# A change to a kernel

A Trainium2 kernel in raw Bass. Each change is traced through the code before it is run; then its result is given, and at the end why.

## The inputs

From the reference program:

~~~python
kernel_name = 'mk_gnn_ffn_d4_gnn_r16_bab3b4'
~~~

The reference program's inputs, by name, type and shape:

~~~text
x: float32 [625, 512]
src: int32 [20000]
dst: int32 [20000]
edge_attr_4: float32 [20000, 4]
edge_attr_8: float32 [20000, 8]
L0_gnn_W1: float32 [512, 512]
L0_gnn_b1: float32 [512]
L0_gnn_W2: float32 [512, 512]
L0_gnn_b2: float32 [512]
L0_ffn_Ws: float32 [512, 8]
L0_ffn_bs: float32 [8]
L0_ffn_W1: float32 [8, 512, 128]
L0_ffn_b1: float32 [8, 128]
L0_ffn_W2: float32 [8, 128, 512]
L0_ffn_b2: float32 [8, 512]
L1_gnn_W_up0: float32 [128, 128]
L1_gnn_W_up1: float32 [128, 128]
L1_gnn_W_mlp1: float32 [8, 64]
L1_gnn_W_mlp2: float32 [64, 64]
L1_gnn_W_mlp3: float32 [64, 64]
L1_gnn_W_mlp4: float32 [64, 512]
L1_gnn_W_out0: float32 [256, 128]
L1_gnn_W_out1: float32 [256, 128]
L1_ffn_W1: float32 [128, 512]
L1_ffn_b1: float32 [128]
L1_ffn_W2: float32 [128, 128]
L1_ffn_b2: float32 [128]
L1_ffn_W3: float32 [512, 128]
L1_ffn_b3: float32 [512]
L2_gnn_W: float32 [512, 1024]
L2_gnn_b: float32 [512]
L2_ffn_W_ih: float32 [4, 2048, 512]
L2_ffn_W_hh: float32 [4, 2048, 512]
L2_ffn_b_ih: float32 [4, 2048]
L2_ffn_b_hh: float32 [4, 2048]
L2_ffn_W_sel: float32 [4, 1536]
L2_ffn_b_sel: float32 [4]
L3_gnn_W_l: float32 [512, 512]
L3_gnn_b_l: float32 [512]
L3_gnn_W_r: float32 [512, 512]
L3_gnn_gamma: float32 [512]
L3_gnn_beta: float32 [512]
L3_ffn_w_q: float32 [512, 512]
L3_ffn_keys: float32 [8, 256, 2, 32]
L3_ffn_weight_down_embed: float32 [4096, 512]
L3_ffn_weight_up_embed: float32 [4096, 512]
~~~

## The kernel

This version passes the check below. Parts that the changes do not touch are left out, as marked.

~~~python
from contextlib import ExitStack
import numpy as np
import concourse.bass as bass
from concourse import mybir
F32 = mybir.dt.float32
F16 = mybir.dt.float16
BF16 = mybir.dt.bfloat16
I32 = mybir.dt.int32
U32 = mybir.dt.uint32
ALU = mybir.AluOpType
ACT = mybir.ActivationFunctionType
X_AXIS = mybir.AxisListType.X
ds = bass.ds
N = 625
D = 512
NT, TN = 5, 125
KC = D // 128
# ... lines 18 to 40 left out
def new_semaphore(nc, name):
    sem = nc.alloc_semaphore(name)
    LIVE.append(sem)
    return sem
# ... lines 45 to 50 left out
    def link(ins):
        count[0] += 1
        ins.then_inc(sem, 1)
        eng.wait_ge(sem, count[0])
# ... lines 55 to 59 left out
        def _(sp):
            for dst, src in pairs:
                sp.dma_start(dst, src).then_inc(loaded, 16)
            sp.wait_ge(loaded, 16 * len(pairs))
# ... lines 64 to 67 left out
        def _(sp):
            for dst, src in pairs:
                sp.dma_start(dst, src).then_inc(loaded, 16)
# ... lines 71 to 75 left out
        def _(sp):
            sp.wait_ge(loaded, total)
    LIVE.append(loaded)
def stage_constants(nc, x_in, x, ident, ones, iota):
    loaded = new_semaphore(nc, "x_loaded")
    made = new_semaphore(nc, "constants_made")
    with nc.Block() as block:
        @block.sync
        def _(sp):
            sp.dma_start(x[:], x_in.rearrange("(i p) d -> p i d", p=TN)).then_inc(loaded, 16)
            sp.wait_ge(loaded, 16)
# ... lines 87 to 95 left out
def stage_graph(nc, src_in, dst_in, dst_rows_in, iota, ident, ones, src_i, dst_f, adj, count, dis, rcount, bounds, more):
    RING = UT
    SETS = 3
    with ExitStack() as ctx:
        def sb(name, shape, dt):
            return ctx.enter_context(nc.sbuf_tensor(name, shape, dt))
# ... lines 102 to 130 left out
        step = new_semaphore(nc, "graph_dve_step")
# ... lines 132 to 146 left out
                def _(g):
                    nc.gpsimd.iota(unit_i[:], pattern=[[1, 1]], base=0, channel_multiplier=1).then_inc(unit_made, 1)
# ... lines 149 to 246 left out
def stage_layernorm(nc, tag, ident, x, xn, xt=None, chunk=None, tiles=NT):
    chunk = chunk or (lambda c: slice(c * 128, (c + 1) * 128))
    with ExitStack() as ctx:
# ... lines 250 to 255 left out
        ps = [ctx.enter_context(nc.psum_tensor(f"{tag}_ps{b}", [128, BANK], F32)) for b in range(2)]
        step = new_semaphore(nc, tag + "_step")
# ... lines 258 to 262 left out
        with nc.Block() as block:
            @block.vector
            def _(v):
                link = linker(v, step)
                for i in range(tiles):
                    last = nc.vector.bn_stats(stats[:, i, :], x[:, i, :])
                link(last)
                for i in range(tiles):
                    last = nc.vector.bn_aggr(mv[:, i, :], stats[:, i, :])
# ... lines 272 to 279 left out
            def _(a):
                a.wait_ge(var_ready, 1)
                nc.scalar.activation(root[:], var[:], ACT.Sqrt).then_inc(rooted, 1)
                if xt is not None:
                    for i in range(tiles):
                        a.wait_ge(turned, i + 1)
                        nc.scalar.copy(xt[:, :, i * TN:(i + 1) * TN], ps[i % 2][:, 0:KC * TN].rearrange("p (c n) -> p c n", c=KC)).then_inc(moved, 1)
# ... lines 287 to 296 left out
def stage_aggregate(nc, tag, src, adj, out_t):
    with ExitStack() as ctx:
        ps = [ctx.enter_context(nc.psum_tensor(f"{tag}_ps{b}", [128, BANK], F32)) for b in range(4)]
        summed = new_semaphore(nc, tag + "_summed")
# ... lines 301 to 304 left out
            def _(pe):
                for k, (c, at, n) in enumerate(jobs):
                    if k >= 4:
                        pe.wait_ge(moved, k - 3)
                    for s in range(NT):
                        m = nc.tensor.matmul(ps[k % 4][:, 0:n], src[:, s, c * 128:(c + 1) * 128], adj[:, s, at:at + n], start=(s == 0), stop=(s == NT - 1))
                    m.then_inc(summed, 1)
            @block.scalar
            def _(a):
                for k, (c, at, n) in enumerate(jobs):
                    a.wait_ge(summed, k + 1)
                    nc.scalar.copy(out_t[:, c, at:at + n], ps[k % 4][:, 0:n]).then_inc(moved, 1)
# ... lines 317 to 320 left out
        def _(v):
            for i in range(NT):
                nc.vector.tensor_scalar(out[:, i, :], x[:, i, :], col[:, i:i + 1], None, ALU.mult).then_inc(done, 1)
            v.wait_ge(done, NT)
def stage_gcn_project(nc, tag, z_t, w, bias, dis, out, x):
    with ExitStack() as ctx:
        tmp = [ctx.enter_context(nc.sbuf_tensor(f"{tag}_tmp{b}", [TN, D], F32)) for b in range(2)]
        ps = [ctx.enter_context(nc.psum_tensor(f"{tag}_ps{b}", [128, BANK], F32)) for b in range(2)]
        ready = new_semaphore(nc, tag + "_ready")
# ... lines 330 to 333 left out
            def _(pe):
                for i in range(NT):
                    if i >= 2:
                        pe.wait_ge(read, i - 1)
                    for c in range(KC):
                        m = nc.tensor.matmul(ps[i % 2][0:TN, :], z_t[:, c, i * TN:(i + 1) * TN], w[:, c, :], start=(c == 0), stop=(c == KC - 1))
                    m.then_inc(ready, 1)
# ... lines 341 to 353 left out
def weights_gcn(sb, w1_in, b1_in, w2_in, b2_in):
    w1, w2 = sb("gcn_w1", [128, KC, D]), sb("gcn_w2", [128, KC, D])
    b1, b2 = sb("gcn_b1", [TN, D]), sb("gcn_b2", [TN, D])
    return (w1, b1, w2, b2), [(w1[:], w1_in.rearrange("(c k) n -> k c n", k=128)), (w2[:], w2_in.rearrange("(c k) n -> k c n", k=128)),
                              (b1[:], rows(b1_in, TN)), (b2[:], rows(b2_in, TN))]
def layer_gcn(nc, x, ident, adj, dis, w1, b1, w2, b2):
    with ExitStack() as ctx:
        def sb(name, shape):
            return ctx.enter_context(nc.sbuf_tensor(name, shape, F32))
        xn, h, z_t = sb("gcn_xn", [TN, NT, D]), sb("gcn_h", [TN, NT, D]), sb("gcn_zt", [128, KC, N])
# ... lines 364 to 369 left out
def weights_experts(sb, ws_in, bs_in, w1_in, b1_in, w2_in, b2_in):
    ws, bs = sb("moe_ws", [128, KC, EXPERTS]), sb("moe_bs", [TN, EXPERTS])
    w1, b1 = sb("moe_w1", [128, EXPERTS, KC, EXPERT_F]), sb("moe_b1", [128, EXPERTS])
    w2, b2 = sb("moe_w2", [128, EXPERTS, D]), sb("moe_b2", [EXPERTS, D])
# ... lines 374 to 376 left out
def layer_experts(nc, x, ident, ones, ws, bs, w1, b1, w2, b2):
    with ExitStack() as ctx:
        def sb(name, shape, dt=F32):
            return ctx.enter_context(nc.sbuf_tensor(name, shape, dt))
        xn, xt = sb("moe_xn", [TN, NT, D]), sb("moe_xt", [128, KC, N])
        lg, mx = sb("moe_logits", [TN, NT, EXPERTS]), sb("moe_max", [TN, NT, 8])
        at, atf = sb("moe_at", [TN, NT, 8], U32), sb("moe_atf", [TN, NT])
# ... lines 384 to 392 left out
        S = {k: new_semaphore(nc, "moe_" + k) for k in ("step", "no_made", "lg_ready", "neg_ready", "exp_ready", "h_raw", "h_ready", "y_ready", "y_used", "g_turned", "g_moved")}
        with nc.Block() as block:
            @block.gpsimd
            def _(g):
                nc.gpsimd.iota(no_i[:], pattern=[[1, EXPERTS]], base=0, channel_multiplier=0).then_inc(S["no_made"], 1)
# ... lines 398 to 429 left out
            def _(a):
                a.wait_ge(S["neg_ready"], 1)
                for i in range(NT):
                    last = nc.scalar.activation(ex[:, i, :], lg[:, i, :], ACT.Exp, bias=neg[:, i:i + 1], accum_out=total[:, i:i + 1])
# ... lines 434 to 471 left out
def stage_edge_mlp(nc, feats_in, w1_in, w2_in, w3_in, h3_dram):
    CH = 500
    ROUNDS = E // CH // 4
    with ExitStack() as ctx:
        def sb(name, shape, dt=F32):
            return ctx.enter_context(nc.sbuf_tensor(name, shape, dt))
# ... lines 478 to 481 left out
        ps = [[ctx.enter_context(nc.psum_tensor(f"mlp_ps{b}{l}", [128, BANK], F32)) for l in range(3)] for b in range(2)]
# ... lines 483 to 485 left out
            def _(v):
                for w in (w1, w2, w3):
                    nc.vector.memset(w[:], 0.0).then_inc(cleared, 1)
                nc.vector.memset(warm[:], 0.0).then_inc(cleared, 1)
                v.wait_ge(cleared, 4)
# ... lines 491 to 496 left out
        seen = new_semaphore(nc, "mlp_seen")
# ... lines 498 to 509 left out
            def _(g):
                with g.Fori(0, ROUNDS) as i:
                    for b in range(2):
                        g.wait_ge(acted[b], i * 3 + 1)
                        for half in range(2):
                            g.dma_start(f[b][half * RADIAL:(half + 1) * RADIAL, :], feats_in[:, ds(i * (4 * CH) + (2 * b + half) * CH, CH)]).then_inc(fed[b], 16)
# ... lines 516 to 537 left out
def stage_up(nc, xt, up, up0_in, up1_in, up_dram):
    with ExitStack() as ctx:
        w0 = ctx.enter_context(nc.sbuf_tensor("up_w0", [MUL, MUL], F32))
        w1 = ctx.enter_context(nc.sbuf_tensor("up_w1", [MUL, MUL], F32))
        ps = [ctx.enter_context(nc.psum_tensor(f"up_ps{b}", [128, BANK], F32)) for b in range(NT)]
        load_all(nc, "up", [(w0[:], up0_in), (w1[:], up1_in)])
        ready, moved, stored = (new_semaphore(nc, "up_" + k) for k in ("ready", "moved", "stored"))
        with nc.Block() as block:
            @block.tensor
            def _(pe):
                for i in range(NT):
                    for c in range(4):
                        m = nc.tensor.matmul(ps[i][0:TN, c * MUL:(c + 1) * MUL], xt[:, c, i * TN:(i + 1) * TN], (w0 if c == 0 else w1)[:], start=True, stop=True, skip_group_check=True)
                    m.then_inc(ready, 1)
            @block.vector
            def _(v):
                for i in range(NT):
                    v.wait_ge(ready, i + 1)
                    nc.vector.tensor_scalar(up[:, i, :], ps[i][0:TN, :], MUL ** -0.5, None, ALU.mult).then_inc(moved, 1)
            @block.sync
            def _(sp):
                sp.wait_ge(moved, NT)
                sp.dma_start(up_dram.rearrange("(i p) d -> p i d", p=TN), up).then_inc(stored, 16)
                sp.wait_ge(stored, 16)
def stage_jobs(nc, iota, bounds, table, first_table, first_count):
    ROW0 = NT
    with ExitStack() as ctx:
        def sb(name, shape, dt=F32):
            return ctx.enter_context(nc.sbuf_tensor("jobs_" + name, shape, dt))
# ... lines 567 to 569 left out
        step = new_semaphore(nc, "jobs_step")
# ... lines 571 to 647 left out
def add_messages(nc, v, S, msg, acc, i, offset):
    v.wait_ge(S["acc"], i + 1)
    for b in range(2):
        part = msg[:, ds(offset + b * BANK, BANK)]
        last = nc.vector.tensor_tensor(part, acc[b][0:TN, :], part, ALU.add)
# ... lines 653 to 658 left out
        g.sem_inc(S["seen"], 1)
# ... lines 660 to 662 left out
    S = {k: new_semaphore(nc, f"{tag}_{k}") for k in ("tpw", "hot", "dot", "ws0", "out", "vec", "acc", "added", "idx", "seen", "cleared", "h3_in", "ready", "summed")}
    return S, [new_semaphore(nc, f"{tag}_snd_in{a}") for a in range(UT)]
def stage_first_messages(nc, up_dram, h3_dram, B, first_table, first_count, msg):
    S, snd_in = message_semaphores(nc, "fm")
    with ExitStack() as ctx:
        ps_w = [ctx.enter_context(nc.psum_tensor(f"fm_psw{a}", [128, BANK], F32)) for a in range(UT)]
        acc = [ctx.enter_context(nc.psum_tensor(f"fm_acc{a}", [128, BANK], F32)) for a in range(2)]
# ... lines 670 to 673 left out
            def _(sp):
                with sp.Fori(0, bound(sp)) as i:
                    tile = table_load(sp, first_table, 0, i, ET - UT)
                    sp.wait_ge(S["tpw"], i * UT + UT)
                    sp.dma_start(B["h3"][0:HIDDEN, :], h3_dram[:, ds(tile * TE, UNIT)]).then_inc(S["h3_in"], 16)
            @block.gpsimd
            def _(g):
                with g.Fori(0, bound(g)) as i:
                    load_edges(nc, g, S, snd_in, B, up_dram, i, table_load(g, first_table, 0, i, ET - UT))
# ... lines 683 to 709 left out
def stage_message_out(nc, tag, msg, wo0_in, wo1_in, ident, x, out, tiles):
    with ExitStack() as ctx:
        w0 = ctx.enter_context(nc.sbuf_tensor(tag + "_w0", [128, 2, MUL], F32))
        w1 = ctx.enter_context(nc.sbuf_tensor(tag + "_w1", [128, 2, MUL], F32))
        mt = [ctx.enter_context(nc.sbuf_tensor(f"{tag}_mt{b}", [128, 8, TN], F32)) for b in range(2)]
        ps_t = [ctx.enter_context(nc.psum_tensor(f"{tag}_pst{b}", [128, BANK], F32)) for b in range(4)]
        ps_o = [ctx.enter_context(nc.psum_tensor(f"{tag}_pso{b}", [128, BANK], F32)) for b in range(2)]
        load_all(nc, tag, [(w0[:], wo0_in.rearrange("(c k) n -> k c n", k=128)), (w1[:], wo1_in.rearrange("(c k) n -> k c n", k=128))])
        turned, moved, ready, used = (new_semaphore(nc, f"{tag}_{k}") for k in ("turned", "moved", "ready", "used"))
        scale = (2 * MUL) ** -0.5 / 10.0
        with nc.Block() as block:
# ... lines 721 to 738 left out
            def _(a):
                for i, t in enumerate(tiles):
                    if i >= 2:
                        a.wait_ge(ready, i - 1)
                    for b in range(2):
                        k = 2 * i + b
                        a.wait_ge(turned, k + 1)
                        nc.scalar.copy(mt[i % 2][:, 4 * b:4 * b + 4, :], ps_t[k % 4][:, 0:4 * TN].rearrange("p (c n) -> p c n", c=4)).then_inc(moved, 1)
            @block.vector
            def _(v):
                for i, t in enumerate(tiles):
                    v.wait_ge(ready, i + 1)
                    nc.vector.scalar_tensor_tensor(out[:, i, 0:MUL], ps_o[i % 2][0:TN, 0:MUL], scale, x[:, i, 0:MUL], ALU.mult, ALU.add)
                    vec = lambda rows: rows[:, i, MUL:D].rearrange("p (u m) -> p m u", m=3)
                    nc.vector.scalar_tensor_tensor(vec(out), ps_o[i % 2][0:TN, MUL:D].rearrange("p (m u) -> p m u", m=3), scale, vec(x), ALU.mult, ALU.add).then_inc(used, 1)
def layer_tensor_product(nc, x, x_first, ident, src_in, dst_in, bounds, whh, msg, attrs_in, feats_in, up0_in, up1_in, w1_in, w2_in, w3_in, w4_in,
                         wo0_in, wo1_in, up_dram, h3_dram):
    at = [0]
    def spare(parts, cols, dt=F32):
        lo, at[0] = at[0], at[0] + 2 * cols
        return whh[0:parts, lo:lo + 2 * cols].bitcast(dt)
    B = {"y": spare(TE, ET * 4), "y3": spare(TE, ET * 4), "w4": spare(128, D), "iota": spare(128, GROUPS * TN), "src_i": spare(TE, ET, I32), "dst_f": spare(TE, ET),
         "h3": spare(128, UNIT)}
    for k, cols, dt in (("idx", 1, I32), ("snd", D, F32), ("hot", TN, F32), ("ws0", MUL, F32), ("dot", MUL, F32), ("m", 1024, F32)):
        B[k] = [spare(TE, cols, dt) for a in range(UT)]
    table = spare(1, 3 * (SHADOW + 1), I32).rearrange("p (k n) -> p k n", k=3)
    stage_edge_mlp(nc, feats_in, w1_in, w2_in, w3_in, h3_dram)
    with ExitStack() as ctx:
        def sb(name, shape, dt=F32):
            return ctx.enter_context(nc.sbuf_tensor(name, shape, dt))
        xn = spare(TN, NT * D).rearrange("p (t d) -> p t d", t=NT)
        xt = spare(128, 4 * N).rearrange("p (c n) -> p c n", c=4)
        up = spare(TN, NT * D).rearrange("p (t d) -> p t d", t=NT)
        first_table, first_count = sb("first_jobs", [1, 3, FIRST_JOBS], I32), sb("first_count", [1, 1], I32)
        numbers, dst_i = spare(128, GROUPS * TN, I32), spare(TE, ET, I32)
        load_all(nc, "tp", [(B["y"], attrs_in), (B["w4"][0:HIDDEN, :], w4_in), (B["src_i"], src_in), (dst_i, dst_in)])
        stage_layernorm(nc, "tp_ln", ident, x, xn, xt, lambda c: slice(0, MUL) if c == 0 else slice(MUL + c - 1, D, 3))
        stage_up(nc, xt, up, up0_in, up1_in, up_dram)
        step, numbered, padded = (new_semaphore(nc, "tp_" + k) for k in ("step", "numbered", "padded"))
        with nc.Block() as block:
            @block.vector
            def _(v):
                link = linker(v, step)
                link(nc.vector.tensor_scalar(B["y"], B["y"], SILU_2MOM / HIDDEN ** 0.5, None, ALU.mult))
                link(nc.vector.tensor_scalar(B["y3"], B["y"], 3.0 ** -0.5, None, ALU.mult))
                link(nc.vector.tensor_copy(B["dst_f"], dst_i))
                v.wait_ge(numbered, 1)
                link(nc.vector.tensor_copy(B["iota"], numbers))
            @block.gpsimd
            def _(g):
                nc.gpsimd.memset(B["w4"][HIDDEN:128, :], 0.0).then_inc(padded, 1)
                nc.gpsimd.memset(B["h3"][HIDDEN:128, :], 0.0).then_inc(padded, 1)
                g.wait_ge(padded, 2)
                nc.gpsimd.iota(numbers, pattern=[[1, GROUPS * TN]], base=0, channel_multiplier=0).then_inc(numbered, 1)
# ... lines 793 to 796 left out
def layer_ode(nc, x, x_first, ident, ones, B, src_msg, w1t_in, b1_in, w2t_in, b2_in, b2_row_in, w3_in, w3t_in, b3_in, b3_row_in, whh_in, whh):
    up_dram, h3_dram, table, msg, wo0_in, wo1_in = src_msg
    STEPS = N - 1
    DT = 1.0 / STEPS
    UN = 4
    CHUNK = GATES // 2
    with ExitStack() as ctx:
        def sb(name, shape, dt=F32):
            return ctx.enter_context(nc.sbuf_tensor(name, shape, dt))
        def spare(lo, cols):
            return whh[:, lo:lo + 2 * cols].bitcast(F32)
        top = CELLS * CELL_COLS - 2 * 2560
# ... lines 809 to 815 stand in the diff
        b3_wide = spare(top + 2 * 1536, KC * 96).rearrange("p (c n) -> p c n", c=KC)
        b2_parts, m0_parts = (sb("ode_" + k, [128, 128], BF16) for k in ("b2_parts", "m0_parts"))
        part16 = sb("ode_part16", [96, 128], BF16)
        ones16 = sb("ode_ones16", [128, 1], BF16)
        a_col = sb("ode_a", [128, 1])
        warm = sb("ode_warm", [128, 1])
        busy_w, busy_x = sb("ode_busy_w", [128, 128], F16), sb("ode_busy_x", [128, 512], F16)
        b_col = [sb(f"ode_b_{q}", [128, 4]) for q in range(UN)]
# ... lines 824 to 841 stand in the diff
        with nc.Block() as block:
# ... lines 843 to 850 stand in the diff
                    m = nc.tensor.matmul(ps_a[:, 0:128], w3[:, c, :], w1t[:, c, :], start=(c == 0), stop=(c == KC - 1))
                m.then_inc(S["ps"], 1)
                for c in range(KC):
                    nc.tensor.matmul(ps_u[:, 0:1], w1t[:, c, :], b3[:, c:c + 1], start=(c == 0), stop=(c == KC - 1))
                for c in range(KC):
                    m = nc.tensor.matmul(ps_z[:, 0:1], w1t[:, c, :], xt[:, c, 0:1], start=(c == 0), stop=(c == KC - 1))
                m.then_inc(S["ps"], 1)
                pe.wait_ge(S["b3_wide"], KC)
                for c in range(KC):
                    m = nc.tensor.matmul(ps_o[0][0:96, 0:128], b3_wide[:, c, :], w1t[:, c, :], start=(c == 0), stop=(c == KC - 1))
                m.then_inc(S["ps"], 1)
            @block.vector
            def _(v):
                link = linker(v, S["step"])
# ... lines 865 to 868 left out
                        link(nc.vector.tensor_copy(parts[p:p + 1, :], part16[p:p + 1, :]))
                        link(nc.vector.tensor_tensor(wide[:], wide[:], part16[:], ALU.subtract))
                link(nc.vector.memset(b3_wide, 0.0))
                for c in range(KC):
                    nc.vector.tensor_scalar(b3_wide[:, c, :], b3_wide[:, c, :], b3[:, c:c + 1], None, ALU.add).then_inc(S["b3_wide"], 1)
                split_rows(b2_wide, b2_parts)
# ... lines 875 to 893 stand in the diff
            return m
        def busy(cols, rounds=BUSY):
            for _ in range(rounds):
                for j in range(4):
                    nc.tensor.matmul(ps_busy[32 * j:32 * j + 32, 0:cols], busy_w[:, 32 * j:32 * j + 32], busy_x[:, 0:cols], start=True, stop=True, skip_group_check=True)
# ... lines 899 to 947 left out
        def steps_tensor(pe, i, fill, gap):
            for r in range(UN):
                k = i * (4 * UN) + 4 * r
                b = b_col[r]
                for s in range(4):
                    fill(6 * r + (0, 2, 3, 4)[s], BUSY_A)
                    pe.wait_ge(S["a"], k + (s + 1))
                    quarters(ps_a, w2t, a_col[:], False, True).then_inc(S["wa"], 1)
                    if s == 0:
                        pe.wait_ge(S["zb"], i * (2 * UN) + (2 * r + 1))
                        quarters(ps_u, ident, zh[:], True, False)
                        fill(6 * r + 1, BUSY_B)
                    elif s == 1:
                        quarters(ps_u, ident, zh[:], True, False)
                        pe.wait_ge(S["zb"], i * (2 * UN) + (2 * r + 2))
# ... lines 963 to 973 left out
                    if s < 3:
                        quarters(ps_u, mt_full if s == 2 else mt_half, b[:, s:s + 1], False, True).then_inc(S["wu"], 1)
                    else:
                        quarters(ps_z, mt_sixth, b[:, 3:4], False, True).then_inc(S["wz"], 1)
                    quarters(ps_a, b2_parts, ones16[:], True, False)
        def steps_scalar(a, i):
            for r in range(UN):
                for s in range(4):
                    if s == 0:
                        a.wait_ge(S["wz"], i * UN + (r + 1))
                        nc.scalar.activation(a_col[:], ps_z[:, 0:1], ACT.Tanh).then_inc(S["a"], 1)
                        nc.scalar.activation(zh[:], ps_z[:, 0:1], ACT.Identity, bias=m0h[:]).then_inc(S["zb"], 1)
                        a.wait_ge(S["out"], i * UN + (r + 1))
                    else:
                        a.wait_ge(S["wu"], i * (3 * UN) + (3 * r + s))
                        nc.scalar.activation(a_col[:], ps_u[:, 0:1], ACT.Tanh).then_inc(S["a"], 1)
                    a.wait_ge(S["wa"], i * (4 * UN) + (4 * r + s + 1))
                    nc.scalar.activation(b_col[r][:, s:s + 1], ps_a[:, 0:1], ACT.Tanh).then_inc(S["b"], 1)
                    if s == 0:
                        nc.scalar.activation(zf[:], ps_z[:, 0:1], ACT.Identity, bias=m0f[:]).then_inc(S["zb"], 1)
        def step_sum(v, i, r):
# ... lines 995 to 1000 left out
            nc.vector.tensor_tensor(sums[:, ds(i * UN + (r + 1), 1)], psum_b[:], b[:, 3:4], ALU.add).then_inc(S["out"], 1)
        with nc.Block() as block:
            @block.sync
            def _(sp):
                with sp.Fori(0, SHADOW + 1) as i:
                    tile = table_load(sp, table, 0, i, ET - UT)
                    sp.wait_ge(M["tpw"], i * UT + UT)
                    sp.dma_start(B["h3"][0:HIDDEN, :], h3_dram[:, ds(tile * TE, UNIT)]).then_inc(M["h3_in"], 16)
            @block.gpsimd
            def _(g):
                with g.Fori(0, SHADOW) as i:
                    load_edges(nc, g, M, snd_in, B, up_dram, i, table_load(g, table, 0, i, ET - UT))
            @block.tensor
            def _(pe):
# ... lines 1015 to 1017 left out
                quarters(ps_z, ident, z0[:], True, True).then_inc(S["wz"], 1)
                quarters(ps_a, b2_parts, ones16[:], True, False)
# ... lines 1020 to 1027 left out
            def _(a):
                nc.scalar.activation(warm[:], b2[:], ACT.Tanh)
                with a.Fori(0, SHADOW) as i:
                    steps_scalar(a, i)
# ... lines 1032 to 1051 left out
        with nc.Block() as block:
            @block.tensor
            def _(pe):
                with pe.Fori(SHADOW, STEPS // UN) as i:
                    steps_tensor(pe, i, lambda n, cols: busy(cols) if n else None, lambda r, s: None)
            @block.scalar
            def _(a):
                with a.Fori(SHADOW, STEPS // UN) as i:
                    steps_scalar(a, i)
            @block.vector
            def _(v):
                with v.Fori(SHADOW, STEPS // UN) as i:
# ... lines 1064 to 1069 stand in the diff
                link = linker(v, new_semaphore(nc, "ode_scan"))
                a_buf, b_buf, w = sums, sums2, 1
                while w < N:
                    link(nc.vector.tensor_copy(b_buf[:, 0:w], a_buf[:, 0:w]))
                    link(nc.vector.tensor_tensor(b_buf[:, w:N], a_buf[:, w:N], a_buf[:, 0:N - w], ALU.add))
                    a_buf, b_buf, w = b_buf, a_buf, 2 * w
                assert a_buf is sums
                link(nc.vector.tensor_scalar(sums[:], sums[:], DT / 6, None, ALU.mult))
# ... lines 1078 to 1093 stand in the diff
    PIECES = KC * GATES // PIECE
    raw = [ctx.enter_context(nc.sbuf_tensor(f"split_raw{b}", [128, PIECE], F32)) for b in range(2)]
    big = ctx.enter_context(nc.sbuf_tensor("split_big", [128, PIECE], F32))
    rest = ctx.enter_context(nc.sbuf_tensor("split_rest", [128, PIECE], F32))
    piece_in = [new_semaphore(nc, f"split_in{b}") for b in range(2)]
    scaled = new_semaphore(nc, "split_scaled")
    step = new_semaphore(nc, "split_step")
    seen = new_semaphore(nc, "split_seen")
    @block.sync
    def _(sp):
        sp.sem_inc(scaled, 2)
        with sp.Fori(0, CELLS) as s:
            for m in range(PIECES):
                sp.wait_ge(scaled, s * PIECES + (m + 1))
                c, part = m // (GATES // PIECE), m % (GATES // PIECE)
                sp.dma_start(raw[m % 2][:], whh_in[:, ds((s * KC + c) * GATES + part * PIECE, PIECE)]).then_inc(piece_in[m % 2], 16)
    @block.gpsimd
    def _(g):
        with g.Fori(0, CELLS) as s:
            for m in range(PIECES):
# ... lines 1114 to 1118 left out
                nc.gpsimd.tensor_scalar(big[:], raw[m % 2][:], 64.0, None, ALU.mult).then_inc(scaled, 1)
                g.wait_ge(scaled, s * PIECES + (m + 3))
                g.sem_inc(seen, 1)
                nc.gpsimd.tensor_copy(hi, big[:]).then_inc(step, 1)
                g.wait_ge(step, k + 1)
                g.sem_inc(seen, 1)
                nc.gpsimd.tensor_tensor(rest[:], big[:], hi, ALU.subtract).then_inc(step, 1)
                g.wait_ge(step, k + 2)
                g.sem_inc(seen, 1)
                nc.gpsimd.tensor_scalar(rest[:], rest[:], 2048.0, None, ALU.mult).then_inc(step, 1)
                g.wait_ge(step, k + 3)
                g.sem_inc(seen, 1)
                nc.gpsimd.tensor_copy(lo, rest[:]).then_inc(step, 1)
def stage_mean_project(nc, tag, xt, z_t, w_self, w_mean, bias, rcount, h):
    with ExitStack() as ctx:
        tmp = [ctx.enter_context(nc.sbuf_tensor(f"{tag}_tmp{b}", [TN, D], F32)) for b in range(2)]
        ps = [ctx.enter_context(nc.psum_tensor(f"{tag}_ps{b}", [128, BANK], F32)) for b in range(4)]
        ready = new_semaphore(nc, tag + "_ready")
# ... lines 1137 to 1149 left out
            def _(v):
                for i in range(NT):
                    v.wait_ge(ready, i + 1)
                    nc.vector.scalar_tensor_tensor(tmp[i % 2][:], ps[2 * (i % 2) + 1][0:TN, :], rcount[:, i:i + 1], bias[:], ALU.mult, ALU.add).then_inc(read, 1)
                    v.wait_ge(read, i + 1)
                    nc.vector.tensor_tensor(h[:, i, :], ps[2 * (i % 2)][0:TN, :], tmp[i % 2][:], ALU.add).then_inc(done, 1)
                v.wait_ge(done, NT)
def stage_add(nc, tag, x, parts):
    step = new_semaphore(nc, tag + "_added")
    with nc.Block() as block:
        @block.vector
        def _(v):
            link = linker(v, step)
            for part in parts:
                for i in range(NT):
                    last = nc.vector.tensor_tensor(x[:, i, :], x[:, i, :], part[:, i, :], ALU.add)
                link(last)
def layer_mean(nc, x, ident, adj, rcount, w_in, b_in):
    with ExitStack() as ctx:
        def sb(name, shape):
            return ctx.enter_context(nc.sbuf_tensor(name, shape, F32))
        w, b = sb("sage_w", [128, 2 * KC, D]), sb("sage_b", [TN, D])
        xn, xt, z_t = sb("sage_xn", [TN, NT, D]), sb("sage_xt", [128, KC, N]), sb("sage_zt", [128, KC, N])
# ... lines 1173 to 1179 left out
QUADS = CELLS * 16
BLOCKS, BLOCK = 3, 156
EARLY = N - BLOCKS * BLOCK
def stage_input_gates(nc, xt, wih_in, bias_a_in, bias_b_in, bias, scale, xg):
    STORE = 2 * KC
    with ExitStack() as ctx:
        def sb(name, shape, dt=F32):
            return ctx.enter_context(nc.sbuf_tensor(name, shape, dt))
# ... lines 1188 to 1190 left out
        ps = [ctx.enter_context(nc.psum_tensor(f"ig_ps{b}", [128, BANK], F32)) for b in range(4)]
        S = {k: new_semaphore(nc, "ig_" + k) for k in ("ready", "moved", "bias", "bias_in")}
# ... lines 1193 to 1197 left out
            def _(sp):
                sp.dma_start(bias[:], bias_a_in).then_inc(S["bias_in"], 16)
                sp.dma_start(bb[:], bias_b_in).then_inc(S["bias_in"], 16)
                for l in range(groups):
                    if l >= 2:
                        sp.wait_ge(S["ready"], (l - 1) * STORE)
                    sp.dma_start(w[l % 2][:], wih_in[l * STORE:(l + 1) * STORE].rearrange("u k (c m) -> k u c m", c=KC)).then_inc(w_in[l % 2], 16)
            @block.scalar
            def _(a):
                for l in range(groups):
                    a.wait_ge(S["moved"], STORE * (l + 1))
                    a.dma_start(xg[l // 2, l % 2, :, 0:EARLY, :], out[l % 2][:]).then_inc(stored[l % 2], 16)
                for b in range(2):
                    a.wait_ge(stored[b], 16 * groups // 2)
# ... lines 1212 to 1236 left out
def stage_input_logits(nc, xt, wselx, bsel, xsel):
    with ExitStack() as ctx:
        ps = [ctx.enter_context(nc.psum_tensor(f"il_ps{b}", [128, BANK], F32)) for b in range(2)]
        ready, step = (new_semaphore(nc, "il_" + k) for k in ("ready", "step"))
        with nc.Block() as block:
            @block.tensor
            def _(pe):
                for b, (at, n) in enumerate(HALVES):
                    for c in range(KC):
                        m = nc.tensor.matmul(ps[b][0:CELLS, 0:n], wselx[:, c, :], xt[:, c, at:at + n], start=(c == 0), stop=(c == KC - 1))
                m.then_inc(ready, 1)
            @block.vector
            def _(v):
# ... lines 1250 to 1253 left out
                for b, (at, n) in enumerate(HALVES):
                    last = nc.vector.tensor_scalar(xsel[0:CELLS, at:at + n], ps[b][0:CELLS, 0:n], bsel[:], None, ALU.add)
                link(last)
def stage_lstm(nc, whh, xt, wih_in, bias, scale, xg, xsel, pairs, wsel, ident, gsel, hist):
    UN = 2
    LOOPS = (N - 1) // UN
# ... lines 1260 to 1263 left out
    with ExitStack() as ctx:
        def sb(name, shape, dt=F32):
            return ctx.enter_context(nc.sbuf_tensor(name, shape, dt))
# ... lines 1267 to 1290 left out
        S = {k: new_semaphore(nc, "lstm_" + k) for k in (
            "xg0_in", "init", "c_ready", "o", "w_ready", "h_made", "hp_ready", "logits", "best", "rows_first", "rows_out", "evac_a", "evac_o",
            "gates", "out_gate", "acted", "out_acted", "fi", "tanh_c", "kept", "seen_v", "seen_a", "seen_g", "seen_pe", "xg_used", "late_used", "late_moved", "late_stored")}
        with nc.Block() as block:
# ... lines 1295 to 1332 left out
            def _(v):
# ... lines 1334 to 1357 left out
                def step(k):
# ... lines 1359 to 1382 left out
                last = (LOOPS - 1) * UN
# ... lines 1384 to 1534 left out
def stage_hist_out(nc, hist, ident, x):
    with ExitStack() as ctx:
        ps = [ctx.enter_context(nc.psum_tensor(f"ho_ps{b}", [128, BANK], F32)) for b in range(2)]
# ... lines 1538 to 1540 left out
            def _(pe):
                for i in range(NT):
                    if i >= 2:
                        pe.wait_ge(used, i - 1)
                    for c in range(KC):
                        m = nc.tensor.transpose(ps[i % 2][0:TN, c * 128:(c + 1) * 128], hist[:, i * TN:(i + 1) * TN, c], ident[:])
                    m.then_inc(turned, 1)
            @block.vector
            def _(v):
                for i in range(NT):
                    v.wait_ge(turned, i + 1)
                    nc.vector.scalar_tensor_tensor(x[:, i, :], ps[i % 2][0:TN, :], 1.0 / 2048, x[:, i, :], ALU.mult, ALU.add).then_inc(used, 1)
def layer_lstm(nc, x, ident, whh, wih_in, bih_in, bhh_in, wsel_h_in, wsel_x_in, bsel_in, pairs_in, gsel_in, xg):
    with ExitStack() as ctx:
        def sb(name, shape):
            return ctx.enter_context(nc.sbuf_tensor(name, shape, F32))
# ... lines 1557 to 1559 left out
        bias, scale = sb("l_bias", [128, QUADS]), sb("l_scale", [128, QUADS])
        wselx = sb("l_wselx", [128, KC, CELLS])
        loads = begin_loads(nc, "lsel", [(wcell[:], wsel_h_in), (wselx[:], wsel_x_in), (bsel[:], bsel_in), (pairs[:], pairs_in), (gsel[:], gsel_in)])
        with nc.sbuf_tensor("l_xn", [TN, NT, D], F32) as xn:
            stage_layernorm(nc, "l_ln", ident, x, xn, xt)
        stage_input_gates(nc, xt, wih_in, bih_in, bhh_in, bias, scale, xg)
        hist = sb("l_hist", [128, N, KC])
        xsel = sb("l_xsel", [128, N])
        end_loads(nc, loads)
        stage_input_logits(nc, xt, wselx, bsel, xsel)
        step = new_semaphore(nc, "l_wsel_step")
        with nc.Block() as block:
            @block.vector
            def _(v):
                link = linker(v, step)
                for c in range(2 * KC):
                    last = nc.vector.tensor_tensor(wsel[:, c, :].rearrange("p (e o) -> p e o", e=CELLS), wcell[:, c, :].unsqueeze(2).broadcast_to([128, CELLS, CELLS]),
                                                   wcell[:, c, :].unsqueeze(1).broadcast_to([128, CELLS, CELLS]), ALU.subtract)
                link(last)
                link(nc.vector.tensor_scalar(wsel[:], wsel[:], PAIR_SCALE / 2, None, ALU.mult))
        stage_lstm(nc, whh, xt, wih_in, bias, scale, xg, xsel, pairs, wsel, ident, gsel, hist)
        stage_hist_out(nc, hist, ident, x)
def layer_batchnorm(nc, x, ident, adj, rcount, wl_in, bl_in, wr_in, gamma_in, beta_in):
    with ExitStack() as ctx:
        def sb(name, shape):
            return ctx.enter_context(nc.sbuf_tensor(name, shape, F32))
        wl, wr, bl = sb("bn_wl", [128, KC, D]), sb("bn_wr", [128, KC, D]), sb("bn_bl", [TN, D])
        gamma, beta = sb("bn_gamma", [TN, D]), sb("bn_beta", [TN, D])
        xn, xt, z_t, h = sb("bn_xn", [TN, NT, D]), sb("bn_xt", [128, KC, N]), sb("bn_zt", [128, KC, N]), sb("bn_h", [TN, NT, D])
        sq = sb("bn_sq", [TN, NT, D])
        mean, var, root, r, t = (sb("bn_" + k, [TN, D]) for k in ("mean", "var", "root", "r", "t"))
        allones = sb("bn_ones", [TN, TN])
        loads = begin_loads(nc, "bn", [(wl[:], wl_in.rearrange("(c k) n -> k c n", k=128)), (wr[:], wr_in.rearrange("(c k) n -> k c n", k=128)),
                            (bl[:], rows(bl_in, TN)), (gamma[:], rows(gamma_in, TN)), (beta[:], rows(beta_in, TN))])
        stage_layernorm(nc, "bn_ln", ident, x, xn, xt)
        stage_aggregate(nc, "bn_a", xn, adj, z_t)
        end_loads(nc, loads)
        stage_mean_project(nc, "bn_p", xt, z_t, wr, wl, bl, rcount, h)
        ps = [ctx.enter_context(nc.psum_tensor(f"bn_ps{b}", [128, BANK], F32)) for b in range(2)]
        made, ready, step, squared, summed, rooted = (new_semaphore(nc, "bn_" + k) for k in ("made", "ready", "step", "squared", "summed", "rooted"))
        with nc.Block() as block:
            @block.gpsimd
            def _(g):
                nc.gpsimd.memset(allones[:], 1.0).then_inc(made, 1)
            @block.tensor
            def _(pe):
                pe.wait_ge(made, 1)
# ... lines 1607 to 1609 left out
                for i in range(NT):
                    pe.wait_ge(squared, i + 1)
                    m = nc.tensor.matmul(ps[1][0:TN, :], allones[:], sq[:, i, :], start=(i == 0), stop=(i == NT - 1))
                m.then_inc(summed, 1)
            @block.scalar
            def _(a):
                for i in range(NT):
                    a.wait_ge(ready, i + 1)
                    nc.scalar.activation(sq[:, i, :], h[:, i, :], ACT.Square).then_inc(squared, 1)
                a.wait_ge(ready, NT + 1)
                nc.scalar.activation(root[:], var[:], ACT.Sqrt).then_inc(rooted, 1)
# ... lines 1621 to 1626 stand in the diff
                    nc.vector.tensor_tensor(h[:, i, :], h[:, i, :], mean[:], ALU.subtract).then_inc(ready, 1)
                v.wait_ge(summed, 2)
                nc.vector.tensor_scalar(var[:], ps[1][0:TN, :], 1.0 / N, LN_EPS, ALU.mult, ALU.add).then_inc(ready, 1)
                v.wait_ge(rooted, 1)
                link(nc.vector.reciprocal(r[:], root[:]))
                newton_rsqrt(nc, link, r[:], var[:], t[:])
                link(nc.vector.tensor_tensor(r[:], r[:], gamma[:], ALU.mult))
                for i in range(NT):
                    last = nc.vector.tensor_tensor(sq[:, i, :], h[:, i, :], r[:], ALU.mult)
                link(last)
                for i in range(NT):
# ... lines 1638 to 1646 stand in the diff
    loads = [(wq[:], wq_in.rearrange("(c k) n -> k c n", k=128)), (keys[:], keys_in), (wd[:], wd_in), (wu[:], wu_in.rearrange("(c k) n -> k c n", k=128))]
    return (wq, keys, wd, wu), loads
def layer_peer(nc, x, ident, loads, wq, keys, wd, wu):
    with ExitStack() as ctx:
        def sb(name, shape, dt=F32):
            return ctx.enter_context(nc.sbuf_tensor(name, shape, dt))
        xn, xt, qt = sb("pe_xn", [TN, NT, D]), sb("pe_xt", [128, KC, N]), sb("pe_qt", [128, KC, N])
        stage_layernorm(nc, "pe_ln", ident, x, xn, xt)
# ... lines 1655 to 1658 left out
        ps_o = ctx.enter_context(nc.psum_tensor("pe_pso", [128, BANK], F32))
        jobs = [(c, at, n) for c in range(KC) for at, n in HALVES]
        q_ready, q_moved = new_semaphore(nc, "pe_q_ready"), new_semaphore(nc, "pe_q_moved")
        with nc.Block() as block:
# ... lines 1663 to 1671 left out
            def _(a):
                for k, (c, at, n) in enumerate(jobs):
                    a.wait_ge(q_ready, k + 1)
                    nc.scalar.activation(qt[:, c, at:at + n], ps_q[k % 2][:, 0:n], ACT.Copy, scale=float(1.0 / np.sqrt(1.0 + 1e-5))).then_inc(q_moved, 1)
        def two(name, shape, dt=F32):
# ... lines 1677 to 1682 left out
        step = [new_semaphore(nc, f"pe_step{p}") for p in range(2)]
        S = {k: new_semaphore(nc, "pe_" + k) for k in ("sims", "simmed", "neg", "exp", "heads", "shares", "joined", "gated", "down", "gelu", "turned", "wt", "out", "added", "seen", "seen_g", "seen_a", "cleared", "zeroed")}
# ... lines 1685 to 1687 left out
        with nc.Block() as block:
# ... lines 1689 to 1719 left out
            def _(a):
                a.wait_ge(S["cleared"], 1)
                nc.scalar.activation(warm_out[:], warm[:], ACT.Exp)
                def copy_sims(g):
# ... lines 1724 to 1726 left out
                    for p in range(2):
                        if g >= 1:
                            if h == 0 and p == 0:
                                a.sem_inc(S["seen_a"], 1)
                            a.wait_ge(step[p], (g - 1) * STEPS_HEAD + SIM_FREE)
# ... lines 1732 to 1736 left out
                for g in range(NT * PAIR_HEADS):
# ... lines 1738 to 1740 left out
                    for p in range(2):
                        a.wait_ge(step[p], g * STEPS_HEAD + TOP_MADE)
# ... lines 1743 to 1795 left out
                            v.sem_inc(S["seen"], 1)
# ... lines 1797 to 1804 left out
                            v.sem_inc(S["seen"], 1)
# ... lines 1806 to 1821 left out
                        v.sem_inc(S["seen"], 1)
                        v.wait_ge(S["exp"], h * 2 + (i * HEADS + 2))
                        v.sem_inc(S["seen"], 1)
# ... lines 1825 to 1834 left out
        def _(sp):
            sp.dma_start(out.rearrange("(i p) d -> p i d", p=TN), x[:]).then_inc(stored, 16)
            sp.wait_ge(stored, 16)
# ... lines 1838 to 1844 left out
        def sb(name, shape, dt=F32):
            return ctx.enter_context(nc.sbuf_tensor(name, shape, dt))
# ... lines 1847 to 1869 left out
                def _(v):
                    for i in range(NT):
                        nc.vector.tensor_tensor(adj[:, i, i * TN:(i + 1) * TN], adj[:, i, i * TN:(i + 1) * TN], ident[0:TN, 0:TN], ALU.subtract).then_inc(cleared, 1)
                    v.wait_ge(cleared, NT)
# ... lines 1874 to 1963 left out
~~~

## The check

Each version is built for the chip and then run in the instruction-level simulator with its race detector on. The run must end, and the outputs must be finite and agree with the reference within bounds. A version can fail by a data race, a semaphore race, a deadlock, NaN or inf, wrong values, a read of memory that it has not written, or a refusal by the build. The simulator fills memory that was never written with NaN and refuses most reads of bytes that still belong to an earlier tile. The race detector takes semaphore waits and drains, with what follows from them, as order. Queue order serves between TensorE's matmuls and transposes, except in the row-tile case below; on another engine it does not order a compute instruction's write after an earlier compute instruction's read, whatever the distance. It also counts as data races, when nothing orders them, two engines on one PSUM bank and 32-partition quadrant, reads included; two matmuls from different row tiles of one tiling mode into one bank and quadrant; and two Pool instructions in which different Q7 cores both read or both write the same 16 partitions, the cores being counted from each operand's start partition. A wait on an engine's compute instruction covers its earlier compute instructions. Most reads of SBUF or PSUM bytes last written under another tensor's name are refused, padding included.

## Change 1, to the kernel above

~~~diff
--- before.py
+++ after.py
@@ -809,7 +809,7 @@
         xn, xt = sb("ode_xn", [TN, 1, D]), spare(top, KC * TN).rearrange("p (c n) -> p c n", c=KC)
         w1t, w3 = (spare(top + 2 * at, KC * 128).rearrange("p (c n) -> p c n", c=KC) for at in (512, 1024))
         w2t, w3t = sb("ode_w2t", [128, 128]), sb("ode_w3t", [128, D])
-        b1, b2, b3, b3r = sb("ode_b1", [128, 1]), sb("ode_b2", [128, 1]), sb("ode_b3", [128, KC]), sb("ode_b3r", [1, D])
+        b1, b2, b3, b3r = sb("ode_b1", [128, 1]), sb("ode_b2", [128, 1]), sb("ode_b3", [128, KC]), sb("ode_rows", [33, D])
         mt_half, mt_full, mt_third, mt_sixth = (sb("ode_mt" + k, [128, 128]) for k in ("_half", "_full", "_third", "_sixth"))
         m0h, m0f, z0, zh, zf = (sb("ode_" + k, [128, 1]) for k in ("m0h", "m0f", "z0", "zh", "zf"))
         b2_wide, m0_wide = (sb("ode_" + k, [96, 128]) for k in ("b2_wide", "m0_wide"))
@@ -824,18 +824,17 @@
         part, psum_b = sb("ode_part", [128, 1]), sb("ode_p", [128, 1])
         sums = sb("ode_sums", [128, N])
         sums2 = sb("ode_sums2", [128, N])
-        ramp_i, ramp = sums2[0:1, :].bitcast(I32), sb("ode_ramp", [1, N])
-        onesrow = sb("ode_ones", [1, TN])
+        ramp_i, ramp = sums2[32:33, :].bitcast(I32), sb("ode_ramp", [33, N])
         ps_a, ps_u, ps_z = (ctx.enter_context(nc.psum_tensor("ode_ps" + k, [128, BANK], F32)) for k in "auz")
         ps_o = [ctx.enter_context(nc.psum_tensor(f"ode_pso{b}", [128, BANK], F32)) for b in range(2)]
         BUSY, BUSY_A, BUSY_B = 2, 384, 320
         MORE, EVENT_GAP = 64, 192
         ps_busy = ctx.enter_context(nc.psum_tensor("ode_busy", [128, BANK], F32))
         load_all(nc, "ode", [(w1t, w1t_in.rearrange("(c k) n -> k c n", k=128)), (w2t[:], w2t_in), (w3, w3_in.rearrange("(c k) n -> k c n", k=128)),
-                             (w3t[:], w3t_in), (b1[:], b1_in), (b2[:], b2_in), (b3[:], b3_in), (b3r[:], b3_row_in),
+                             (w3t[:], w3t_in), (b1[:], b1_in), (b2[:], b2_in), (b3[:], b3_in), (b3r[32:33, :], b3_row_in),
                              (b2_wide[:], rows(b2_row_in, 96))])
         stage_layernorm(nc, "ode_ln", ident, x_first, xn, xt, tiles=1)
-        S = {k: new_semaphore(nc, "ode_" + k) for k in ("step", "made", "b3_wide", "ps", "ps_z0", "setup", "a", "b", "wa", "wu", "wz", "zb", "p", "s", "out", "outused")}
+        S = {k: new_semaphore(nc, "ode_" + k) for k in ("step", "made", "b3_wide", "ps", "ps_z0", "setup", "a", "b", "wa", "wu", "wz", "zb", "p", "s", "out", "scaled")}
         M, snd_in = message_semaphores(nc, "sm")
         ps_w = [ctx.enter_context(nc.psum_tensor(f"sm_psw{a}", [128, BANK], F32)) for a in range(UT)]
         acc = ps_o
@@ -843,8 +842,22 @@
             @block.gpsimd
             def _(g):
                 nc.gpsimd.iota(ramp_i, pattern=[[1, N]], base=0, channel_multiplier=0).then_inc(S["made"], 1)
-                nc.gpsimd.memset(onesrow[:], 1.0).then_inc(S["made"], 1)
                 nc.gpsimd.memset(ones16[:], 1.0).then_inc(S["made"], 1)
+                nc.gpsimd.memset(busy_w[:], 0.0).then_inc(S["made"], 1)
+                nc.gpsimd.memset(busy_x[:], 0.0).then_inc(S["made"], 1)
+                nc.gpsimd.memset(b3r[0:32, :], 0.0).then_inc(S["made"], 1)
+                nc.gpsimd.memset(ramp[0:32, :], 0.0).then_inc(S["made"], 1)
+                g.wait_ge(S["made"], 6)
+                nc.gpsimd.tensor_copy(ramp[32:33, :], ramp_i).then_inc(S["made"], 1)
+                nc.gpsimd.memset(ramp[0:1, :], 1.0).then_inc(S["made"], 1)
+                nc.gpsimd.tensor_copy(b3r[0:1, :], xn[0:1, 0, :]).then_inc(S["made"], 1)
+                g.wait_ge(S["made"], 9)
+                nc.gpsimd.tensor_scalar(ramp[32:33, :], ramp[32:33, :], DT, None, ALU.mult).then_inc(S["made"], 1)
+            @block.scalar
+            def _(a):
+                a.wait_ge(S["ps"], 1)
+                for mt, scale in ((mt_half, DT / 2), (mt_full, DT), (mt_third, DT / 3), (mt_sixth, DT / 6)):
+                    nc.scalar.activation(mt[:], ps_a[:, 0:128], ACT.Copy, scale=scale).then_inc(S["scaled"], 1)
             @block.tensor
             def _(pe):
                 for c in range(KC):
@@ -875,19 +888,12 @@
                 v.wait_ge(S["ps"], 3)
                 link(nc.vector.tensor_scalar(m0_wide[:], ps_o[0][0:96, 0:128], DT, None, ALU.mult))
                 split_rows(m0_wide, m0_parts)
-                link(nc.vector.tensor_scalar(mt_half[:], ps_a[:, 0:128], DT / 2, None, ALU.mult))
-                link(nc.vector.tensor_scalar(mt_full[:], ps_a[:, 0:128], DT, None, ALU.mult))
-                link(nc.vector.tensor_scalar(mt_third[:], ps_a[:, 0:128], DT / 3, None, ALU.mult))
-                link(nc.vector.tensor_scalar(mt_sixth[:], ps_a[:, 0:128], DT / 6, None, ALU.mult))
                 link(nc.vector.tensor_scalar(m0f[:], ps_u[:, 0:1], DT, None, ALU.mult))
                 link(nc.vector.tensor_scalar(m0h[:], ps_u[:, 0:1], DT / 2, None, ALU.mult))
                 link(nc.vector.tensor_tensor(z0[:], ps_z[:, 0:1], b1[:], ALU.add))
                 link(nc.vector.memset(sums[:, 0:1], 0.0))
-                link(nc.vector.memset(busy_w[:], 0.0))
-                link(nc.vector.memset(busy_x[:], 0.0))
-                v.wait_ge(S["made"], 3)
-                link(nc.vector.tensor_copy(ramp[:], ramp_i))
-                link(nc.vector.tensor_scalar(ramp[:], ramp[:], DT, None, ALU.mult))
+                v.wait_ge(S["made"], 10)
+                v.wait_ge(S["scaled"], 4)
         def quarters(ps, w, col, start, stop):
             for j in range(4):
                 m = nc.tensor.matmul(ps[32 * j:32 * j + 32, 0:1], w[:, 32 * j:32 * j + 32], col, start=start, stop=stop, skip_group_check=True)
@@ -1064,6 +1070,7 @@
                     for r in range(UN):
                         step_sum(v, i, r)
             split_weights(nc, block, ctx, whh_in, whh)
+        ps_out = (*ps_o, ps_a, ps_u, ps_busy)
         with nc.Block() as block:
             @block.vector
             def _(v):
@@ -1078,16 +1085,14 @@
                 v.sem_inc(S["setup"], 1)
                 for i in range(NT):
                     v.wait_ge(S["ps_z0"], i + 1)
-                    nc.vector.tensor_tensor(x[:, i, :], x[:, i, :], ps_o[i % 2][0:TN, :], ALU.add).then_inc(S["outused"], 1)
+                    nc.vector.tensor_tensor(x[:, i, :], x[:, i, :], ps_out[i][0:TN, :], ALU.add)
             @block.tensor
             def _(pe):
+                for i in range(NT):
+                    nc.tensor.matmul(ps_out[i][0:TN, :], ramp[:, i * TN:(i + 1) * TN], b3r[:], start=True, stop=False)
                 pe.wait_ge(S["setup"], 1)
                 for i in range(NT):
-                    if i >= 2:
-                        pe.wait_ge(S["outused"], i - 1)
-                    nc.tensor.matmul(ps_o[i % 2][0:TN, :], onesrow[:], xn[0:1, 0, :], start=True, stop=False)
-                    nc.tensor.matmul(ps_o[i % 2][0:TN, :], ramp[:, i * TN:(i + 1) * TN], b3r[:], start=False, stop=False)
-                    nc.tensor.matmul(ps_o[i % 2][0:TN, :], sums[:, i * TN:(i + 1) * TN], w3t[:], start=False, stop=True).then_inc(S["ps_z0"], 1)
+                    nc.tensor.matmul(ps_out[i][0:TN, :], sums[:, i * TN:(i + 1) * TN], w3t[:], start=False, stop=True).then_inc(S["ps_z0"], 1)
     stage_message_out(nc, "mout", msg, wo0_in, wo1_in, ident, x, x, range(NT))
 def split_weights(nc, block, ctx, whh_in, whh):
     PIECE = 512
@@ -1621,6 +1626,9 @@
             @block.vector
             def _(v):
                 link = linker(v, step)
+                for i in range(NT):
+                    last = nc.vector.tensor_tensor(xn[:, i, :], x[:, i, :], xn[:, i, :], ALU.add)
+                link(last)
                 v.wait_ge(summed, 1)
                 link(nc.vector.tensor_scalar(mean[:], ps[0][0:TN, :], 1.0 / N, None, ALU.mult))
                 for i in range(NT):
@@ -1638,9 +1646,8 @@
                     last = nc.vector.tensor_tensor(h[:, i, :], sq[:, i, :], beta[:], ALU.add)
                 link(last)
                 for i in range(NT):
-                    last = nc.vector.scalar_tensor_tensor(sq[:, i, :], h[:, i, :], 0.0, xn[:, i, :], ALU.max, ALU.add)
+                    last = nc.vector.scalar_tensor_tensor(x[:, i, :], h[:, i, :], 0.0, xn[:, i, :], ALU.max, ALU.add)
                 link(last)
-        stage_add(nc, "bn", x, [sq])
 def weights_peer(sb, wq_in, keys_in, wd_in, wu_in):
     wq, keys = sb("pe_wq", [128, KC, D]), sb("pe_keys", [128, 2, KEYS])
     wd, wu = sb("pe_wd", [128, KC, KEYS]), sb("pe_wu", [128, 2, D])
~~~

### Trace

1. Hunks in order.
- 809: `b3r` becomes `ode_rows` [33, D].
- 824: `ramp_i` moves to `sums2[32:33]`. `ramp` becomes [33, N]. `onesrow` goes. The `b3_row_in` load targets `b3r[32:33, :]`. Semaphore `outused` is replaced by `scaled`.
- 843: GpSimd takes the `busy_w` and `busy_x` memsets, the fill of `b3r` and `ramp`, and the `DT` scale, all counted on `made`. A new ScalarE block writes the four `mt_*` from `ps_a` and increments `scaled`.
- 875: VectorE loses those instructions and waits for `made >= 10` and `scaled >= 4`.
- 1064: `ps_out = (*ps_o, ps_a, ps_u, ps_busy)`.
- 1078: five `start=True` matmuls with K=33 run before the `setup` wait. Five K=128 matmuls follow it. The `outused` waits go.
- 1621: batchnorm adds `x` into `xn` at the head of the vector block.
- 1638: the last op writes `x` directly and `stage_add` goes.

2. Count of `made`. The increments are iota 1, `ones16` 2, `busy_w` 3, `busy_x` 4, `b3r[0:32]` 5 and `ramp[0:32]` 6, followed by `g.wait_ge(S["made"], 6)`. Three more give 7 to 9, followed by `g.wait_ge(S["made"], 9)`. The scale gives 10. Can a wait be met by the wrong increments? Exactly six are issued before the first wait and nine before the second, because the issuer itself blocks there. VectorE's 10 is the total, so each wait has one meaning.

3. Writers of the new bytes.
- `b3r` row 32 comes from `load_all`, whose sync body ends in `sp.wait_ge(loaded, 16 * len(pairs))`. Rows 0 to 31 are memset, and row 0 is overwritten from `xn[0:1, 0, :]` after the wait for 6.
- `xn` is written by `stage_layernorm` in an earlier block.
- `ramp` rows 0 to 31 are memset, row 0 is set to 1.0 after the wait for 6, row 32 is copied from `ramp_i` after the same wait and scaled after the wait for 9.

All 33 rows of both tensors are written under their own names. `ramp_i` is written and read under `sums2`. The scan overwrites `sums2` several blocks later. The two tensors grow in partitions only, and `onesrow` frees 500 bytes.

4. Pool neighbours without a wait. The check counts it as a race when different Q7 cores both read or both write the same 16 partitions, with cores counted from each operand's start partition. The Trainium skill, GPSIMD Engine Reference, says that consecutive Pool instructions are not a barrier between cores, so only the two waits separate the groups.

First group, which only writes:
- iota starts at 32, so core 0 writes 32 to 47.
- `memset(ones16[:])` has 128 partitions starting at 0, so core 2 writes 32 to 47.
- `busy_w` and `busy_x` are also [128, ...] from 0, so core 2 again writes 32 to 47.

The iota and the `ones16` memset are adjacent, with no wait between them. They address different tensors, so the bytes are disjoint. The rule as stated speaks of partitions and not of bytes, and it lists read against read, which is no byte hazard at all. It is therefore a rule about the 16-partition group, like the PSUM bank rule beside it. Before the change `ramp_i` started at partition 0, so core 0 owned partitions 0 to 15 in all three instructions. The move to `sums2[32:33, :]` creates the mismatch: core 0 and core 2 both write group 32 to 47, and nothing orders them.

5. Second group, after the wait for 6. The copy reads and writes group 32 to 47 by core 0. `memset(ramp[0:1])` and the `b3r[0:1]` copy use group 0 to 15 by core 0. No other core appears. The scale follows the wait for 9 and stands alone. The `b3r[0:32]` and `ramp[0:32]` memsets use cores 0 and 1 on groups 0 and 1, the same as the 128-partition memsets. The mismatch is confined to iota against the three full-height memsets.

6. PSUM in the setup block. ScalarE reads `ps_a[:, 0:128]` after `ps >= 1`, which the last `ps_a` matmul raises. TensorE then writes `ps_u`, `ps_z` and `ps_o[0]`, each declared as its own [128, BANK] tensor. The printed VectorE lines read `ps_o[0]`, `ps_u` and `ps_z` only, since all four `ps_a` reads were removed. One engine is therefore on `ps_a`. The next TensorE write to it comes in the following block, and `v.wait_ge(S["scaled"], 4)` holds this block until the copies finish. `ACT.Copy` with an immediate scale, from PSUM to fp32 SBUF, is a legal ScalarE operand set.

7. Final ODE block, values. Tile i gets `ramp[:, i*125:(i+1)*125]` [33, 125] against `b3r` [33, 512]. Row 0 gives 1·xn[0], rows 1 to 31 give 0·0, and row 32 gives n·DT·b3. That equals the two removed matmuls. `start=True` clears the bits of its own bank only. The five banks are distinct: i=0 and 1 use `ps_o`, i=2 uses `ps_a`, i=3 uses `ps_u` and i=4 uses `ps_busy`. The later `start=False` matmul finds the bits set on partitions 0 to 124 and adds. With no bank reused, the `outused` waits guard nothing.

8. Final ODE block, order. VectorE reads `ps_out[i]` after `ps_z0 >= i+1`. TensorE is then on bank i+1, so the banks differ. Do the K=33 and K=128 matmuls into one bank count as different row tiles? Both start at partition 0, which is row tile 0, so queue order serves. The early matmuls overwrite `ps_a` and `ps_u` without a wait, and their last ScalarE readers belong to the previous block. The adds have lost their `then_inc`. The old code had no wait on the last `outused` counts either, so ordering towards `stage_message_out` rested on the block end, whose code is not among the printed lines.

9. Batchnorm. `xn` is last read by `stage_layernorm` and `stage_aggregate` in earlier blocks. The printed TensorE and ScalarE lines of this block use `sq` and `h`; lines 1607 to 1609 are left out. The five adds read `x` and write disjoint `xn[:, i, :]`, then `link(last)` waits. The final op writes `x` after several links, so the write follows the earlier read. The result max(h, 0) + xn + x equals the old sum up to rounding order. The `link(last)` at the end replaces the wait in `stage_add`.

10. Weighing. Semaphore counts, written bytes, PSUM banks and arithmetic all close. The open item is step 4: iota at start partition 32 beside 128-partition memsets, with the first wait only after all six. It arises on every schedule and in the setup block, before any later access. The doubt is whether the detector applies the partition rule across different tensors. If it needs overlapping bytes, the version passes. On the rule as worded, the forecast is a data race.

Verdict before the run: it fails with a data race (chance of passing: 36 in 100).

### Result

The version failed with a data race.

~~~text
RaceCondition: Serialization hazard (Pool instruction with Q7 core 0 writing SBUF partitions 32-47 then Pool instruction with Q7 core 2 writing SBUF partitions 32-47): the earlier instruction is Pool instruction #71 and engine Pool is only synchronized with Pool instructions through #70 when the current instruction issues; two Q7 cores both reading, or both writing, the same 16 SBUF partitions at the same time can corrupt data and hang the Pool engine (seen on trn2 hardware). Make the Pool engine wait for the earlier instruction's completion before it issues the current one.
Earlier instruction:
I-2880 :  PL Iota out=[dt.int32@ode_sums2_set+20000:[[625, 1], [1, 625]]] pattern=[[1, 625]] base=0 channel_multiplier=0  update:S[ode_made]++1
Current instruction:
I-2881 :  PL Memset out=[dt.bfloat16@ode_ones16_set:[[1, 128], [1, 1]]] mode=Const constant=16256  update:S[ode_made]++1
~~~

## Trying a fix

Step 4 found it: the earlier instruction, I-2880, is the iota into `ode_sums2_set` at partition 32, the current one, I-2881, the `ones16` memset, with cores 0 and 2 writing 32-47. A repair must make Pool wait for the iota's `made` increment before any full-height memset.

~~~diff
--- before.py
+++ after.py
@@ -843,4 +843,5 @@
             def _(g):
                 nc.gpsimd.iota(ramp_i, pattern=[[1, N]], base=0, channel_multiplier=0).then_inc(S["made"], 1)
+                g.wait_ge(S["made"], 1)
                 nc.gpsimd.memset(ones16[:], 1.0).then_inc(S["made"], 1)
                 nc.gpsimd.memset(busy_w[:], 0.0).then_inc(S["made"], 1)
~~~

Only the iota has incremented `made` when Pool waits for 1, so all three full-height memsets follow its completion. The next five increments are issued after the wait, and the totals 6, 9 and 10 stand, so no semaphore race or deadlock arises. The later copies at partition 32 already follow the wait for 6. What remains is a second fault hidden in the final ODE block's banks or in the batchnorm lines; their printed order looks closed. Chance of passing: 86 in 100.

The patched version passed the check.

The run confirms that a wait between the iota and the memsets cures the fault in the simulator; the patched version was not run on a chip. It gives up the overlap of the iota with the Pool memsets. "must make Pool wait for the iota's `made` increment before any full-height memset" is too strong: an iota issued after a wait on those memsets is ordered too. "The later copies at partition 32" is one copy, `ramp[32:33, :]`; the scale follows the wait for 9.

## Why change 1 failed

The deciding rule comes from the check and the message: two Pool instructions in which different Q7 cores write the same 16 partitions need a wait or an explicit drain between them, even when the tensors differ. The original kernel had no such wait either. There `sums2[0:1, :]` started the iota at partition 0, so the core that wrote its group was the one that wrote it in the memsets. The message reports corruption and hangs seen on trn2.

The trace in hindsight. Step 4 decided it and holds. The doubt of step 10 is settled: the detector applies the rule across different tensors with disjoint bytes. The `busy_w` and `busy_x` memsets, which step 5 counts in the same mismatch, fall behind the same added wait. No second fault showed. Steps 3, 6, 8 and 9 rested partly on left-out lines (the head of `load_all`, `split_rows`, the block end, the first batchnorm matmuls); the pass of the patched version clears them for the simulator only.

To carry over. When a change adds a Pool compute instruction, moves the start partition of one of its operands or removes a wait, count the Q7 core of each 16-partition group from each operand's start and compare it with every Pool instruction that no wait or drain separates from it. Where different cores write the same group, or both read it, the two instructions need a wait or an explicit drain between them, even if the tensors differ.
